# Reordering the ACT and DVE instruction streams in the drain after the slot loop (groups 7 to 10, chunks 2 and 3)

A Trainium2 kernel in raw Bass, reviewed for correctness before it was run.

## The reference

~~~python
import numpy as np
import jax
import jax.numpy as jnp
def _softmax(x, axis=-1):
    return jax.nn.softmax(x, axis=axis)
def _gelu(x):
    return jax.nn.gelu(x, approximate=True)
def _silu(x):
    return jax.nn.silu(x)
def _sigmoid(x):
    return jax.nn.sigmoid(x)
def _layernorm(x, axis=-1, eps=1e-05):
    m = jnp.mean(x, axis=axis, keepdims=True)
    v = jnp.var(x, axis=axis, keepdims=True)
    return (x - m) / jnp.sqrt(v + eps)
def _scatter_add(tgt, idx, src, axis=0):
    return tgt.at[idx].add(src)
def _segment_sum(src, seg, n):
    return jax.ops.segment_sum(src, seg, n)
kernel_name = 'mk_vit_tower_cls_d1_tok_img1024_r4_167cc9'
def setup_inputs(seed: int=0):
    np.random.seed(seed)
    _w = jnp.asarray
    def _rec_inputs():
        import jax
        import jax.numpy as jnp
        _rk = jax.random.key(seed)
        x = -0.00016672 + 0.999947 * jax.random.normal(jax.random.fold_in(_rk, 1), (32, 3, 96, 96), jnp.float32)
        cls_tok = 0.02 * jax.random.normal(jax.random.fold_in(_rk, 5), (1, 1, 256), jnp.float32)
        return (x, cls_tok)
    x, cls_tok = _rec_inputs()
    def _L0_tok_setup():
        import jax, jax.numpy as jnp
        import numpy as np
        IN_CH, P, EMB, IMG_H, IMG_W = (3, 16, 256, 96, 96)
        N_PATCH = IMG_H // P * (IMG_W // P)
        key = jax.random.key(seed)
        k1, k2, k3, k4, k5 = jax.random.split(key, 5)
        x = jax.random.normal(k1, (64, IN_CH, IMG_H, IMG_W), dtype=jnp.float32)
        W = jax.random.normal(k2, (P * P * IN_CH, EMB), dtype=jnp.float32) * 0.02
        b = jax.random.normal(k3, (EMB,), dtype=jnp.float32) * 0.02
        cls_token = jax.random.normal(k4, (1, 1, EMB), dtype=jnp.float32)
        pos_emb = jax.random.normal(k5, (N_PATCH + 1, EMB), dtype=jnp.float32)
        return {'x': x, 'W': W, 'b': b, 'cls_token': cls_token, 'pos_emb': pos_emb}
    _L0_tok_all = _L0_tok_setup()
    _L0_tok_in = {k: v for k, v in _L0_tok_all.items() if k in ('W', 'b', 'cls_token', 'pos_emb')}
    del _L0_tok_all
    def _L0_attn_setup():
        import jax, jax.numpy as jnp
        import numpy as np
        HIDDEN = 256
        NUM_HEADS = 16
        HEAD_DIM = HIDDEN // NUM_HEADS
        LN_EPS = 1e-05
        def layernorm(x, w, b, eps=LN_EPS):
            mu = jnp.mean(x, axis=-1, keepdims=True)
            var = jnp.mean(jnp.square(x - mu), axis=-1, keepdims=True)
            return (x - mu) * jax.lax.rsqrt(var + eps) * w + b
        key = jax.random.key(seed)
        ks = jax.random.split(key, 7)
        B, S = (4, 512)
        s_in = 1.0 / np.sqrt(HIDDEN)
        return {'hidden_states': jax.random.normal(ks[0], (B, S, HIDDEN), jnp.float32), 'qkv_w': jax.random.uniform(ks[1], (3 * HIDDEN, HIDDEN), jnp.float32, -s_in, s_in), 'qkv_b': jax.random.uniform(ks[2], (3 * HIDDEN,), jnp.float32, -s_in, s_in), 'o_w': jax.random.uniform(ks[3], (HIDDEN, HIDDEN), jnp.float32, -s_in, s_in), 'o_b': jax.random.uniform(ks[4], (HIDDEN,), jnp.float32, -s_in, s_in), 'q_norm_w': jnp.ones((HEAD_DIM,), jnp.float32), 'q_norm_b': jnp.zeros((HEAD_DIM,), jnp.float32), 'k_norm_w': jnp.ones((HEAD_DIM,), jnp.float32), 'k_norm_b': jnp.zeros((HEAD_DIM,), jnp.float32)}
    _L0_attn_all = _L0_attn_setup()
    _L0_attn_in = {k: v for k, v in _L0_attn_all.items() if k in ('qkv_w', 'qkv_b', 'o_w', 'o_b', 'q_norm_w', 'q_norm_b', 'k_norm_w', 'k_norm_b')}
    del _L0_attn_all
    def _L0_ffn_setup():
        import jax, jax.numpy as jnp
        import numpy as np
        DIM = 256
        HIDDEN = 768
        SCALE = 1.0 / 127.0
        def _dequant(w_int, dtype):
            return w_int.astype(dtype) * jnp.asarray(SCALE, dtype)
        key = jax.random.key(seed)
        k_x, k_g, k_u, k_d = jax.random.split(key, 4)
        x = jax.random.normal(k_x, (4, 512, DIM), dtype=jnp.float32)
        w_gate = jax.random.randint(k_g, (HIDDEN, DIM), -127, 128, dtype=jnp.int32)
        w_up = jax.random.randint(k_u, (HIDDEN, DIM), -127, 128, dtype=jnp.int32)
        w_down = jax.random.randint(k_d, (DIM, HIDDEN), -127, 128, dtype=jnp.int32)
        return {'x': x, 'w_gate': w_gate, 'w_up': w_up, 'w_down': w_down}
    _L0_ffn_all = _L0_ffn_setup()
    _L0_ffn_in = {k: v for k, v in _L0_ffn_all.items() if k in ('w_gate', 'w_up', 'w_down')}
    del _L0_ffn_all
    return {'x': x, 'cls_tok': cls_tok, 'L0_tok_W': _L0_tok_in['W'], 'L0_tok_b': _L0_tok_in['b'], 'L0_tok_cls_token': _L0_tok_in['cls_token'], 'L0_tok_pos_emb': _L0_tok_in['pos_emb'], 'L0_attn_qkv_w': _L0_attn_in['qkv_w'], 'L0_attn_qkv_b': _L0_attn_in['qkv_b'], 'L0_attn_o_w': _L0_attn_in['o_w'], 'L0_attn_o_b': _L0_attn_in['o_b'], 'L0_attn_q_norm_w': _L0_attn_in['q_norm_w'], 'L0_attn_q_norm_b': _L0_attn_in['q_norm_b'], 'L0_attn_k_norm_w': _L0_attn_in['k_norm_w'], 'L0_attn_k_norm_b': _L0_attn_in['k_norm_b'], 'L0_ffn_w_gate': _L0_ffn_in['w_gate'], 'L0_ffn_w_up': _L0_ffn_in['w_up'], 'L0_ffn_w_down': _L0_ffn_in['w_down']}
def reference(x, cls_tok, L0_tok_W, L0_tok_b, L0_tok_cls_token, L0_tok_pos_emb, L0_attn_qkv_w, L0_attn_qkv_b, L0_attn_o_w, L0_attn_o_b, L0_attn_q_norm_w, L0_attn_q_norm_b, L0_attn_k_norm_w, L0_attn_k_norm_b, L0_ffn_w_gate, L0_ffn_w_up, L0_ffn_w_down):
    import jax
    import jax.numpy as jnp
    def _L0_tok_ref(x, W, b, cls_token, pos_emb):
        import jax, jax.numpy as jnp
        import numpy as np
        IN_CH, P, EMB, IMG_H, IMG_W = (3, 16, 256, 96, 96)
        N_PATCH = IMG_H // P * (IMG_W // P)
        B, C, H, Wd = x.shape
        p = P
        xp = x.reshape(B, C, H // p, p, Wd // p, p)
        xp = jnp.transpose(xp, (0, 2, 4, 3, 5, 1)).reshape(B, -1, p * p * C)
        tok = jnp.einsum('bnf,fe->bne', xp, W) + b
        cls = jnp.broadcast_to(cls_token, (B, 1, tok.shape[-1]))
        out = jnp.concatenate([cls, tok], axis=1) + pos_emb
        return out
    def _L0_attn_ref(hidden_states, qkv_w, qkv_b, o_w, o_b, q_norm_w, q_norm_b, k_norm_w, k_norm_b):
        import jax, jax.numpy as jnp
        import numpy as np
        HIDDEN = 256
        NUM_HEADS = 16
        HEAD_DIM = HIDDEN // NUM_HEADS
        LN_EPS = 1e-05
        def layernorm(x, w, b, eps=LN_EPS):
            mu = jnp.mean(x, axis=-1, keepdims=True)
            var = jnp.mean(jnp.square(x - mu), axis=-1, keepdims=True)
            return (x - mu) * jax.lax.rsqrt(var + eps) * w + b
        B, S, _ = hidden_states.shape
        H, D = (NUM_HEADS, HEAD_DIM)
        qkv = hidden_states @ qkv_w.T + qkv_b
        q, k, v = jnp.split(qkv, 3, axis=-1)
        q = q.reshape(B, S, H, D)
        k = k.reshape(B, S, H, D)
        v = v.reshape(B, S, H, D)
        q = layernorm(q, q_norm_w, q_norm_b)
        k = layernorm(k, k_norm_w, k_norm_b)
        scale = 1.0 / np.sqrt(D).astype(np.float32)
        scores = jnp.einsum('bqhd,bkhd->bhqk', q, k) * scale
        weights = jax.nn.softmax(scores, axis=-1)
        attn = jnp.einsum('bhqk,bkhd->bqhd', weights, v)
        attn = attn.reshape(B, S, H * D)
        return attn @ o_w.T + o_b
    def _L0_ffn_ref(x, w_gate, w_up, w_down):
        import jax, jax.numpy as jnp
        import numpy as np
        DIM = 256
        HIDDEN = 768
        SCALE = 1.0 / 127.0
        def _dequant(w_int, dtype):
            return w_int.astype(dtype) * jnp.asarray(SCALE, dtype)
        wg = _dequant(w_gate, x.dtype)
        wu = _dequant(w_up, x.dtype)
        wd = _dequant(w_down, x.dtype)
        gate = jnp.einsum('bsd,hd->bsh', x, wg)
        up = jnp.einsum('bsd,hd->bsh', x, wu)
        h = jax.nn.silu(gate) * up
        return jnp.einsum('bsh,dh->bsd', h, wd)
    h = _L0_tok_ref(x, L0_tok_W, L0_tok_b, L0_tok_cls_token, L0_tok_pos_emb)
    h = jnp.concatenate([jnp.broadcast_to(cls_tok, (h.shape[0], 1, h.shape[2])), h], axis=1)
    h = h + _L0_attn_ref(_layernorm(h, axis=-1), L0_attn_qkv_w, L0_attn_qkv_b, L0_attn_o_w, L0_attn_o_b, L0_attn_q_norm_w, L0_attn_q_norm_b, L0_attn_k_norm_w, L0_attn_k_norm_b)
    h = h + _L0_ffn_ref(_layernorm(h, axis=-1), L0_ffn_w_gate, L0_ffn_w_up, L0_ffn_w_down)
    return h
_drawn_inputs = setup_inputs
def setup_inputs(seed=0):
    import zlib
    import numpy as np
    out = dict(_drawn_inputs(seed))
    spreads = {'L0_attn_q_norm_w': (1.0, 0.2),
     'L0_attn_q_norm_b': (0.0, 0.45),
     'L0_attn_k_norm_w': (1.0, 0.6),
     'L0_attn_k_norm_b': (0.0, 0.8)}
    factors = {}
    for name, (base, spread) in spreads.items():
        noise = np.random.default_rng([zlib.crc32(name.encode()), seed]).standard_normal(out[name].shape)
        drawn = base * np.exp(spread * noise) if base else spread * noise
        out[name] = jnp.asarray(drawn.astype(out[name].dtype))
    for name, factor in factors.items():
        out[name] = (out[name] * factor).astype(out[name].dtype)
    return out
~~~

## The kernel before

This version passed the check below.

Parts that the change does not touch are left out, as marked.

~~~python
from contextlib import ExitStack
import concourse.bass as bass
from concourse import mybir
from concourse.alu_op_type import AluOpType as ALU
ACT = mybir.ActivationFunctionType
F32 = mybir.dt.float32
F16 = mybir.dt.float16
I32 = mybir.dt.int32
AX = mybir.AxisListType
P = 128
BANK = 512
IMAGES, CH, SIDE, PATCH = 32, 3, 96, 16
GRID = SIDE // PATCH
EMB = 256
KE = EMB // P
TOK = GRID * GRID + 2
TABLE = TOK + 2
FEAT = CH * PATCH * PATCH
KF = FEAT // P
HALF = PATCH // 2
GI = 3
GT = GI * TOK
NG = -(-IMAGES // GI)
LAST_ROWS = (IMAGES - GI * (NG - 1)) * TOK
XIMG = 16
XROWS = XIMG * GRID
XTILES = IMAGES // XIMG
HEADS, HD = 16, 16
QKV = 3 * EMB
SIDE_HEADS = P // TOK
CH_HEADS = P // HD
BLOCKS = GI * KE * SIDE_HEADS
SB = 2
PAIR = 2 * TOK
NPAIR = HEADS // 2
PT_IM = NPAIR * TOK
HID = 768
MT = HID // P
RING = 3
TAIL_RING = 4
CG = 2
NCH = -(-NG // CG)
LN_EPS = 1e-5
RSQRT_MAGIC = float(0x5F3759DF)
NEWTON_TURNS = 3
FFN_SLOT = 3
NEWTON_OPS = 3 * NEWTON_TURNS + 1
QUANT = 1.0 / 127.0
XSCALE = 2.0 ** 11
HSCALE = 2.0 ** -3
# ... lines 51 to 66 left out
def vit_kernel(nc, x, cls_tok, w_emb, b_emb, cls_token, pos_emb, qkv_w, qkv_b, o_w, o_b,
               qn_w, qn_b, kn_w, kn_b, w_gate, w_up, w_down, out):
    with ExitStack() as ctx:
        def sb(name, shape, dt=F32):
            return ctx.enter_context(nc.sbuf_tensor(name, shape, dt))
        def sem(name):
            return ctx.enter_context(nc.semaphore(name))
# ... lines 74 to 91 left out
        lnp = sb("lnp", [P, 4])
        par = sb("par", [P, SIDE_HEADS ** 2])
        qln = sb("qln", [P, 3, SIDE_HEADS])
        kln = sb("kln", [P, 3, SIDE_HEADS])
        bv = sb("bv", [P, EMB])
        mhalf = sb("mhalf", [P, 1])
# ... lines 98 to 111 left out
        v2 = sb("v2", [PAIR, 2, GI, 2 * HD, HEADS // 2])
        qh = sb("qh", [P, KE, GI, SIDE_HEADS, TOK])
        kh = sb("kh", [P, KE * SIDE_HEADS, GT])
        prob = sb("prob", [P, 2, BLOCKS, TOK])
        smax = sb("smax", [P, 2, BLOCKS])
# ... lines 117 to 139 left out
        def bank(name):
            return ctx.enter_context(nc.psum_tensor(name, [P, BANK], F32))
        score_ps = ctx.enter_context(nc.psum_tensor("score_ps", [P, SB, BANK], F32))
        spare_ps = ctx.enter_context(nc.psum_tensor("spare_ps", [P, 2, BANK], F32))
# ... lines 144 to 183 left out
        FW_SETS = MT * KE
        FW_BATCH = 4
        QKT_EVACS = 2 * SIDE_HEADS
        PT_SPLIT = PT_IM + GT
        XCUT_FIRST = 2
        ACT_CUTS = 4
        XT_WP = 3
        XT_BATCHES = KF * (GRID // XT_WP)
        W_BATCHES = (QKV // P) * KE // 4 + KE * KE // 4
        AHEAD = 2
        LOOP_SLOT = FFN_SLOT + 2
        steady = (NG - AHEAD - LOOP_SLOT) // 2
        assert LOOP_SLOT + 2 * steady == NG - AHEAD and NCH * CG == NG + 1
        g0, g1, g2, g3 = (Group(0, n) for n in range(4))
        g7, g8, g9, g10 = (Group(0, NG - n) for n in (4, 3, 2, 1))
        c2, c3, c4, c5 = (Chunk(0, FFN_SLOT + 2 * (NCH - n)) for n in (4, 3, 2, 1))
        def tail_tile(c, m):
            return c.n * MT + m - (c3.n * MT + MT // 2) if isinstance(c.n, int) else -1
# ... lines 202 to 207 left out
        def x2_bank(g):
            return {g7.n: emb_ps, g9.n: ptq_ps1, g10.n: ptq_ps1}.get(g.n, out_ps) if isinstance(g.n, int) else out_ps
        def acc_bank(c):
            return score_ps[:, 0] if in_tail(c, 0) and c.n == c5.n else acc_ps
# ... lines 212 to 221 left out
        FIRST_XS = LOOP_SLOT + AHEAD
# ... lines 223 to 241 left out
        PIECES = 5
        def kh_slots(j):
            second = SIDE_HEADS + (j + 1) % SIDE_HEADS
            return slice(j, second + 1, second - j)
        def half_patches(t, f):
# ... lines 247 to 259 left out
        def _(sp):
# ... lines 261 to 296 left out
            slots(sp, slot)
            move_v(g10)
            for c in range(NCH):
                sp.wait_ge(acc_free, c + 2)
# ... lines 301 to 305 left out
        def _(pool):
# ... lines 307 to 412 left out
            slots(pool, slot)
            norm_qk(g10)
            low_hidden(c3, 0)
            norm_probs(g9)
            low_hidden(c3, 1)
            rstd_of_residual(g8)
            low_hidden(c3, 2)
            keep_residual(g8)
            low_hidden(c3, 3)
            norm_probs(g10)
            low_hidden(c3, 4)
            rstd_of_residual(g9)
            low_hidden(c3, 5)
            keep_residual(g9)
            rstd_of_residual(g10)
            low_hidden(c4, 0)
            low_hidden(c4, 1)
            keep_residual(g10)
            for m in range(2, MT):
                low_hidden(c4, m)
# ... lines 433 to 435 left out
        def _(pe):
# ... lines 437 to 519 left out
            def scores(g):
# ... lines 521 to 528 left out
                for a in range(KE):
                    for im in range(GI):
                        bank, at = divmod((im * KE + a) * SIDE_HEADS, BLOCKS // SB)
                        mm = pe.matmul(score_ps[0:GT, bank, at * TOK:(at + SIDE_HEADS) * TOK],
                                       qh[:, a, im].rearrange("p i q -> p (i q)"),
                                       kh[:, a * SIDE_HEADS:(a + 1) * SIDE_HEADS, im * TOK:(im + 1) * TOK], start=True, stop=True)
                mm.then_inc(scores_done, 1)
            def turn_probs(g):
# ... lines 537 to 542 left out
                for w in range(BLOCKS // 2):
                    im, of_im = divmod(w, SIDE_HEADS)
                    rows = PAIR if of_im == 1 else GT
                    at = im * PT_IM + (0, GT, GT + PAIR)[of_im]
# ... lines 547 to 577 left out
            def turn_xn2(g):
# ... lines 579 to 581 left out
                if x2_bank(g) is ptq_ps1:
                    pe.wait_ge(pt_evac, 2 * NG)
                    pe.wait_ge(x2lo_done, g9.n)
                for k in range(KE):
                    mm = pe.transpose(x2_bank(g)[:, k * GT:(k + 1) * GT], xn2[0:GT, k * P:(k + 1) * P], ident[0:GT, 0:GT])
                mm.then_inc(x2t_done, 1)
            def gate_up(c, m):
                if not c.real:
                    return
                T = CG * GT
# ... lines 592 to 710 left out
            turn_probs(g8)
            scores(g9)
            down(c2, 5)
            attend(g8)
            turn_xn2(g7)
            project_out(g8)
            gate_up(c3, 0)
            turn_qk(g10)
            gate_up(c3, 1)
            down(c3, 0)
            gate_up(c3, 2)
            scores(g10)
            down(c3, 1)
            gate_up(c3, 3)
            turn_probs(g9)
            turn_xn2(g8)
            down(c3, 2)
            gate_up(c3, 4)
            attend(g9)
            down(c3, 3)
            project_out(g9)
            gate_up(c3, 5)
            turn_probs(g10)
            down(c3, 4)
            turn_xn2(g9)
            attend(g10)
            down(c3, 5)
            project_out(g10)
            gate_up(c4, 0)
            gate_up(c4, 1)
            gate_up(c4, 2)
            gate_up(c4, 3)
            turn_xn2(g10)
            down(c4, 0)
            gate_up(c4, 4)
# ... lines 746 to 754 left out
        def _(act):
# ... lines 756 to 784 left out
            def evac_pt(g):
# ... lines 786 to 788 left out
                    act.wait_ge(v2_free, g.n + 2)
                for b in range(2):
                    act.wait_ge(pt_done, 2 * g.n + b + 1)
                    cols = slice(PT_SPLIT) if b == 0 else slice(PT_SPLIT, GI * PT_IM)
                    nc.scalar.copy(pt[:, cols], (ptq_ps0, ptq_ps1)[b][0:PAIR, 0:(PT_SPLIT, GI * PT_IM - PT_SPLIT)[b]]).then_inc(pt_evac, 1)
            def exponentials(g):
                if not g.real:
                    return
                act.wait_ge(sub_done, g.n + 1)
                view = prob[0:GT, g.buf].rearrange("p b k -> p (b k)")
                nc.scalar.activation(view, view, ACT.Exp, scale=float(HD) ** -0.5).then_inc(exp_done, 1)
            def evac_ot(g):
                if not g.real:
                    return
                if positive(g.n):
                    act.wait_ge(o_done, g.n)
                act.wait_ge(v2_free, g.n + 3)
                nc.scalar.copy(ot[:], out_ps[:, 0:KE * GT].rearrange("p (k t) -> p k t", k=KE)).then_inc(ot_evac, 1)
            def evac_x1t(g):
                if not g.real:
                    return
                act.wait_ge(x1t_done, g.n + 1)
                nc.scalar.copy(x1t[:, g.buf], emb_ps[:, 0:KE * GT].rearrange("p (k t) -> p k t", k=KE)).then_inc(x1t_evac, 1)
            def evac_kt(g, copies):
                if not g.real:
                    return
                for c in copies:
                    act.wait_ge(qkt_done, g.n + 1)
                    nc.scalar.activation(kh[:, kh_slots(c)], emb_ps[:, KE * GT:2 * KE * GT].rearrange("p (a t) -> p a t", a=KE),
                                         ACT.Identity, bias=kln[:, 2, c:c + 1], scale=kln[:, 1, c:c + 1]).then_inc(qkt_evac, 1)
            def evac_qt(g, copies):
                if not g.real:
                    return
                for c in copies:
                    act.wait_ge(qkt_done, g.n + 1)
                    nc.scalar.activation(qh[:, :, :, c], emb_ps[:, 0:KE * GT].rearrange("p (a i t) -> p a i t", a=KE, i=GI),
                                         ACT.Identity, bias=qln[:, 2, c:c + 1], scale=qln[:, 1, c:c + 1]).then_inc(qkt_evac, 1)
            def squares(g):
                if not g.real:
                    return
                act.wait_ge(qk_ready, g.n + 1)
                if positive(g.n):
                    act.wait_ge(ss_done, g.n)
                nc.scalar.activation(sq[0:GT], qk[0:GT, g.buf], ACT.Square).then_inc(sq_done, 1)
            def high_x2(g):
                if not g.real:
                    return
                act.wait_ge(x2t_done, g.n + 1)
                nc.scalar.copy(x2hi[:, :, bass.ds(g.n * GT, GT)], x2_bank(g)[:, 0:KE * GT].rearrange("p (k t) -> p k t", k=KE)).then_inc(x2hi_done, 1)
            def tanh_gate(c, m):
                if not c.real:
                    return
                T = CG * GT
                act.wait_ge(gu_done, c.n * MT + m + 1)
                nc.scalar.activation(th[:, ring(c, m), 0:T], gu_bank(c, m)[:, 0:T], ACT.Tanh, scale=0.5 * QUANT / XSCALE).then_inc(tanh_done, 1)
            def high_hidden(c, m):
                if not c.real:
                    return
                T = CG * GT
                act.wait_ge(gu_free, c.n * MT + m + 2)
                nc.scalar.copy(hhi[:, ring(c, m), 0:T], hf[:, ring(c, m), 0:T]).then_inc(hhi_done, 1)
            def slot(i, s):
                c, first = Chunk(i, s), s % 2 == 1
                load_xs(Group(i, s + 3))
                if not first:
                    tanh_gate(c, 3)
                high_x2(Group(i, s - 2))
                evac_pt(Group(i, s - 1))
                if not first:
                    high_hidden(c, 3)
                if s == 0:
                    exponentials(g0)
                if 0 <= s < 3:
                    evac_ffn_weights(ffn_batches(s)[:-1])
                if s > 0:
                    evac_x1t(Group(i, s + 2))
                if s < FFN_SLOT:
                    evac_ot(Group(i, s - 1))
                    if s > 0:
                        evac_ffn_weights(ffn_batches(s)[-1:])
                        exponentials(Group(i, s))
                    evac_kt(Group(i, s + 1), range(SIDE_HEADS))
                    if s == 0:
                        squares(g2)
                    evac_qt(Group(i, s + 1), range(SIDE_HEADS))
                    if s == 0:
                        evac_ffn_weights(ffn_batches(s)[-1:])
                else:
                    tanh_gate(c, 0 if first else 4)
                    exponentials(Group(i, s))
                    high_hidden(c, 0 if first else 4)
                    evac_ot(Group(i, s - 1))
                    evac_kt(Group(i, s + 1), range(SIDE_HEADS))
                    tanh_gate(c, 1 if first else 5)
                    evac_qt(Group(i, s + 1), range(SIDE_HEADS))
                if s > 0:
                    squares(Group(i, s + 2))
                high_hidden(c, 1 if first else 5)
                if first:
                    tanh_gate(c, 2)
                    high_hidden(c, 2)
            def evac_ffn_weights(batches):
                last = 3 * FW_SETS // FW_BATCH - 1
                for b in batches:
                    done = {last - 1: acc_free, last: gu_free}.get(b, fwt_evac)
                    act.wait_ge(fwt_done, b + 1)
                    w, n = divmod(b * FW_BATCH, FW_SETS)
                    src = spare_ps[:, b % 2].bitcast(F16)[:, 0:FW_BATCH * P]
                    if w < 2:
                        dst = (wgt, wut)[w].rearrange("p k (m c) -> p m k c", c=P)[:, n // KE:(n + FW_BATCH) // KE]
                        nc.scalar.copy(dst, src.rearrange("p (m k c) -> p m k c", k=KE, c=P)).then_inc(done, 1)
                    else:
                        for q in range(FW_BATCH):
                            k, m = divmod(n + q, MT)
                            cp = nc.scalar.copy(wdt[:, m, k * P:(k + 1) * P], src[:, q * P:(q + 1) * P])
                        cp.then_inc(done, 1)
            cut_x(1, range(ACT_CUTS // 2))
            evac_x1t(g0)
            evac_x1t(g1)
            squares(g0)
            cut_x(1, range(ACT_CUTS // 2, ACT_CUTS))
            evac_x(range(XT_BATCHES, XT_BATCHES + 2 * XCUT_FIRST))
            act.wait_ge(qln_ready, 4)
            evac_kt(g0, range(SIDE_HEADS))
            evac_qt(g0, range(SIDE_HEADS))
            evac_x(range(XT_BATCHES + 2 * XCUT_FIRST, 2 * XT_BATCHES))
            for m in range(4, 6):
                act.wait_ge(wt_done, m + 1)
                nc.scalar.copy(wo[:, m - 4], (ptq_ps0, ptq_ps1)[m % 2][:, 0:EMB]).then_inc(wt_evac, 1)
            evac_x1t(g2)
            slots(act, slot)
            evac_pt(g8)
            evac_ot(g8)
            high_x2(g7)
            tanh_gate(c3, 0)
            high_hidden(c3, 0)
            evac_kt(g10, range(SIDE_HEADS - 1))
            tanh_gate(c3, 1)
            exponentials(g9)
            evac_kt(g10, range(SIDE_HEADS - 1, SIDE_HEADS))
            evac_qt(g10, range(SIDE_HEADS))
            high_hidden(c3, 1)
            tanh_gate(c3, 2)
            high_hidden(c3, 2)
            tanh_gate(c3, 3)
            evac_pt(g9)
            high_x2(g8)
            high_hidden(c3, 3)
            exponentials(g10)
            tanh_gate(c3, 4)
            evac_ot(g9)
            high_hidden(c3, 4)
            tanh_gate(c3, 5)
            evac_pt(g10)
            high_hidden(c3, 5)
            high_x2(g9)
            evac_ot(g10)
            tiles = [(c4, m) for m in range(MT)] + [(c5, m) for m in range(c5.tiles)]
            tanh_gate(*tiles[0])
            for n, tile in enumerate(tiles):
                if n + 1 < len(tiles):
                    tanh_gate(*tiles[n + 1])
                if n == 2:
                    high_x2(g10)
                high_hidden(*tile)
            act.wait_ge(xs_loaded[NG % 2], 16 * xs_turns(Group(0, NG)))
        @block.vector
        def _(dve):
            dve.wait_ge(ident_ready, 1)
            nc.vector.tensor_copy(ident16[:], ident[:]).then_inc(ident16_ready, 1)
            nc.vector.memset(par[:], 0.0).then_inc(par_ready, 1)
            dve.wait_ge(par_ready, 1)
            nc.vector.tensor_reduce(par[:, 0:CH_HEADS], ident.rearrange("p (r d) -> p r d", d=HD), AX.X, ALU.add).then_inc(par_ready, 1)
            dve.wait_ge(par_ready, 2)
            nc.vector.tensor_reduce(qln[:, 0], par.rearrange("p (i j) -> p i j", j=SIDE_HEADS), AX.X, ALU.add).then_inc(par_ready, 1)
            nc.vector.tensor_reduce(kln[:, 0], par.rearrange("p (i j) -> p j i", j=SIDE_HEADS), AX.X, ALU.add).then_inc(par_ready, 1)
            for f in range(KF):
                dve.wait_ge(x_loaded[0][f // 2], 16)
                nc.vector.tensor_copy(xcut_at(f), half_patches(0, f)).then_inc(xcut_ready[0], 1)
            def evac_x(batches):
                for n in (b for b in batches if dve_evacuates(b)):
                    dve.wait_ge(xt_done, n + 1)
                    nc.vector.tensor_copy(x_patches(n), x_turned(n)).then_inc(xt_evac_dve, 1)
            evac_x(range(XT_BATCHES))
            dve.wait_ge(tok_turned, 1)
            nc.vector.tensor_copy(tok_add[0:GT], out_ps[0:GT, 0:EMB]).then_inc(tok_added, 1)
            dve.wait_ge(wt_evac, 4)
            for k in range(KE):
                nc.vector.tensor_reduce(wmean[:, k], wqkv[:, k, 0:2 * EMB].rearrange("p (h d) -> p h d", d=HD), AX.X, ALU.add).then_inc(means_done, 1)
            for k in range(KE):
                dve.wait_ge(means_done, KE + k)
                nc.vector.tensor_scalar(wmean[:, k], wmean[:, k], 1.0 / HD, None, ALU.mult).then_inc(means_done, 1)
                dve.wait_ge(means_done, KE + k + 1)
                view = wqkv[:, k, 0:2 * EMB].rearrange("p (h d) -> p h d", d=HD)
                nc.vector.tensor_tensor(view, view, wmean[:, k].unsqueeze(2).to_broadcast([P, 2 * HEADS, HD]), ALU.subtract).then_inc(qkv_w_centred, 1)
            dve.wait_ge(tok_added, 1)
            def centre_bias():
                dve.wait_ge(rows_loaded, 16 * 2)
                bview = bqkv[0:GT, 0:2 * EMB].rearrange("p (h d) -> p h d", d=HD)
                nc.vector.tensor_reduce(bmean[0:GT], bview, AX.X, ALU.add).then_inc(bmeans_done, 1)
                dve.wait_ge(bmeans_done, 1)
                nc.vector.tensor_scalar(bmean[0:GT], bmean[0:GT], 1.0 / HD, None, ALU.mult).then_inc(bmeans_done, 1)
                dve.wait_ge(bmeans_done, 2)
                nc.vector.tensor_tensor(bview, bview, bmean[0:GT].unsqueeze(2).to_broadcast([GT, 2 * HEADS, HD]), ALU.subtract).then_inc(qkv_w_centred, 1)
                dve.wait_ge(qkv_w_centred, KE + 1)
            def pair_v_bias():
                for to, of in pair_order(bv[0:GT], bqkv[0:GT, 2 * EMB:QKV]):
                    nc.vector.tensor_copy(to, of).then_inc(bv_ready, 1)
                dve.wait_ge(bv_ready, PIECES)
            def place_ln_params():
                dve.wait_ge(cols_loaded, 16 * 4)
                dve.wait_ge(par_ready, 4)
                for side, ln in enumerate((qln, kln)):
                    for n in range(2):
                        nc.vector.tensor_scalar(ln[:, 1 + n], ln[:, 0], lnp[:, 2 * side + n:2 * side + n + 1], None, ALU.mult).then_inc(qln_ready, 1)
            def shift_scores(g):
                if not g.real:
                    return
                view = score_ps[0:GT, :, 0:BLOCKS // SB * TOK].rearrange("p j (b k) -> p j b k", k=TOK)
                largest = smax[0:GT, g.buf].rearrange("p (j b) -> p j b", j=SB)
                dve.wait_ge(scores_done, g.n + 1)
                nc.vector.tensor_reduce(largest, view, AX.X, ALU.max).then_inc(max_done, 1)
                dve.wait_ge(max_done, g.n + 1)
                if positive(g.n - 1):
                    dve.wait_ge(pt_done, 2 * (g.n - 1))
                nc.vector.tensor_tensor(prob[0:GT, g.buf].rearrange("p (j b) k -> p j b k", j=SB), view,
                                        largest.unsqueeze(3).to_broadcast([GT, SB, BLOCKS // SB, TOK]),
                                        ALU.subtract).then_inc(sub_done, 1)
            def cast_ffn_weight(w):
                dve.wait_ge(ffn_loaded[w], 16)
                nc.vector.tensor_copy(w16[:, w], wraw[:, w]).then_inc(w16_ready, 1)
            def embed_tokens(g):
                if not g.real:
                    return
                dve.wait_ge(emb_done, g.n + 1)
                if positive(g.n - 1):
                    dve.wait_ge(res_ready, g.n - 1)
                nc.vector.tensor_tensor(h_emb[0:GT, g.buf], emb_bank(g)[0:GT, 0:EMB], tok_add[0:GT], ALU.add).then_inc(h_ready, 1)
                dve.wait_ge(h_ready, g.n + 1)
                nc.vector.bn_stats(stats1[0:GT, g.buf], h_emb[0:GT, g.buf]).then_inc(stats1_done, 1)
            def token_variance(g):
                if not g.real:
                    return
                nc.vector.bn_aggr(mv1[0:GT, g.buf], stats1[0:GT, g.buf]).then_inc(mv1_done, 1)
                dve.wait_ge(mv1_done, g.n + 1)
                nc.vector.tensor_scalar(ve1[0:GT, g.buf:g.buf + 1], mv1[0:GT, g.buf, 1:2], LN_EPS, None, ALU.add).then_inc(ve1_done, 1)
            def sum_probs(g):
                if not g.real:
                    return
                dve.wait_ge(exp_done, g.n + 1)
                nc.vector.tensor_reduce(ssum[0:GT, g.buf], prob[0:GT, g.buf], AX.X, ALU.add).then_inc(sum_done, 1)
                dve.wait_ge(sum_done, g.n + 1)
                nc.vector.reciprocal(rsum[0:GT, g.buf], ssum[0:GT, g.buf]).then_inc(rsum_done, 1)
            def norm_tokens(g):
                if not g.real:
                    return
                dve.wait_ge(rstd1_done, g.n + 1)
                if positive(g.n - 1):
                    dve.wait_ge(x1t_done, g.n - 1)
                nc.vector.tensor_scalar(xn1[0:GT, g.buf], h_emb[0:GT, g.buf], mv1[0:GT, g.buf, 0:1], rstd1[0:GT, g.buf:g.buf + 1],
                                        ALU.subtract, ALU.mult).then_inc(xn1_done, 1)
            def add_attention(g):
                if not g.real:
                    return
                dve.wait_ge(o_done, g.n + 1)
                dve.wait_ge(res_ready, g.n + 1)
                if positive(g.n):
                    dve.wait_ge(h2_kept, g.n)
                nc.vector.tensor_tensor(hcur[0:GT], out_ps[0:GT, 0:EMB], h2[0:GT, g.n], ALU.add).then_inc(h2_ready, 1)
                dve.wait_ge(h2_ready, g.n + 1)
                nc.vector.bn_stats(stats2[0:GT], hcur[0:GT]).then_inc(stats2_done, 1)
            def residual_variance(g):
                if not g.real:
                    return
# ... lines 1063 to 1084 left out
                                        bv[0:GT].rearrange("p (c q d) -> p q c d", q=2, d=HD), ALU.add).then_inc(v_ready, 1)
            def sum_squares(g):
                if not g.real:
                    return
                dve.wait_ge(sq_done, g.n + 1)
                nc.vector.tensor_reduce(ss[0:GT, g.buf], sq[0:GT].rearrange("p (h d) -> p h d", d=HD), AX.X, ALU.add).then_inc(ss_done, 1)
            def variance_qk(g):
                if not g.real:
                    return
                dve.wait_ge(ss_done, g.n + 1)
                nc.vector.tensor_scalar(ve_qk[0:GT], ss[0:GT, g.buf], 1.0 / HD, LN_EPS, ALU.mult, ALU.add).then_inc(ve_qk_done, 1)
            def guess_rstd(g):
                if not g.real:
                    return
                y, half = rstd_qk[0:GT, g.buf], newton[0:GT]
                dve.wait_ge(ve_qk_done, g.n + 1)
                if positive(g.n - 1):
                    dve.wait_ge(qkn_done, g.n - 1)
                nc.vector.tensor_scalar(half.bitcast(I32), ve_qk[0:GT].bitcast(I32), 1, None, ALU.arith_shift_right).then_inc(newton_done, 1)
                dve.wait_ge(newton_done, g.n * NEWTON_OPS + 1)
                nc.vector.tensor_scalar(y.bitcast(I32), half.bitcast(I32), -1.0, RSQRT_MAGIC, ALU.mult, ALU.add).then_inc(newton_done, 1)
            def newton_turn(g, t):
                if not g.real:
                    return
                y, half = rstd_qk[0:GT, g.buf], newton[0:GT]
                count = g.n * NEWTON_OPS + 3 * t + 2
                dve.wait_ge(newton_done, count)
                nc.vector.scalar_tensor_tensor(out=half, in0=y, scalar=-0.5, in1=y, op0=ALU.mult, op1=ALU.mult).then_inc(newton_done, 1)
                dve.wait_ge(newton_done, count + 1)
                nc.vector.tensor_tensor(half, half, ve_qk[0:GT], ALU.mult).then_inc(newton_done, 1)
                dve.wait_ge(newton_done, count + 2)
                nc.vector.scalar_tensor_tensor(out=y, in0=half, scalar=1.5, in1=y, op0=ALU.add, op1=ALU.mult)\
                    .then_inc(newton_done if t < NEWTON_TURNS - 1 else rstd_qk_done, 1)
            def low_x2(g):
                if not g.real:
                    return
                dve.wait_ge(x2hi_done, g.n + 1)
                nc.vector.tensor_tensor(x2lo[:, :, bass.ds(g.n * GT, GT)], x2_bank(g)[:, 0:KE * GT].rearrange("p (k t) -> p k t", k=KE),
                                        x2hi[:, :, bass.ds(g.n * GT, GT)], ALU.subtract).then_inc(x2lo_done, 1)
            def hidden(c, m):
                if not c.real:
                    return
                n, T = c.n * MT + m, CG * GT
                dve.wait_ge(tanh_done, n + 1)
                nc.vector.scalar_tensor_tensor(out=th[:, ring(c, m), 0:T], in0=th[:, ring(c, m), 0:T], scalar=1.0, in1=gu_bank(c, m)[:, 0:T],
                                               op0=ALU.add, op1=ALU.mult).then_inc(gated_done, 1)
                dve.wait_ge(gated_done, n + 1)
                nc.vector.scalar_tensor_tensor(out=hf[:, ring(c, m), 0:T], in0=gu_bank(c, m)[:, T:2 * T], scalar=0.5 * (QUANT / XSCALE) ** 2 * HSCALE,
                                               in1=th[:, ring(c, m), 0:T], op0=ALU.mult, op1=ALU.mult).then_inc(gu_free, 1)
            def add_ffn(c):
                if not c.real:
                    return
                dve.wait_ge(down_done, c.n * MT + c.tiles)
                dve.wait_ge(h2_kept, c.n * CG + c.groups)
                for q in range(c.groups):
                    row = h2[0:GT, c.n * CG + q]
                    y = nc.vector.scalar_tensor_tensor(out=row, in0=acc_bank(c)[0:GT, q * EMB:(q + 1) * EMB], scalar=QUANT / HSCALE,
                                                       in1=row, op0=ALU.mult, op1=ALU.add)
                y.then_inc(acc_free, 1)
            def slot(i, s):
                embedded, attended = Group(i, s + 2), Group(i, s - 1)
                c, first = Chunk(i, s), s % 2 == 1
                if s > 0:
                    if s > 1:
                        embed_tokens(embedded)
                    if first:
                        low_x2(Group(i, s - 2))
                    if s > 1 and embedded.real:
                        dve.wait_ge(stats1_done, embedded.n + 1)
                    newton_turn(Group(i, s + 1), 0)
                    if s > 1:
                        token_variance(embedded)
                    newton_turn(Group(i, s + 1), 1)
                    if s > 1:
                        norm_tokens(embedded)
                    if not first:
                        hidden(c, 3)
                        low_x2(Group(i, s - 2))
                    newton_turn(Group(i, s + 1), 2)
                shift_scores(Group(i, s))
                if 0 <= s < 2:
                    cast_ffn_weight(s + 1)
                hidden(c, 0 if first else 4)
                if first:
                    add_ffn(Chunk(i, s - 2))
                sum_probs(Group(i, s))
                bias_qk(embedded)
                hidden(c, 1 if first else 5)
                bias_v(embedded)
                if s == 0:
                    embed_tokens(g3)
                    dve.wait_ge(stats1_done, g3.n + 1)
                    token_variance(g3)
                add_attention(attended)
                if attended.real:
                    dve.wait_ge(stats2_done, attended.n + 1)
                sum_squares(embedded)
                residual_variance(attended)
                if first:
                    hidden(c, 2)
                variance_qk(embedded)
                guess_rstd(embedded)
                if s == 0:
                    norm_tokens(g3)
                norm_residual(attended)
            for g in (g0, g1):
                embed_tokens(g)
                dve.wait_ge(stats1_done, g.n + 1)
                token_variance(g)
                norm_tokens(g)
            centre_bias()
            bias_qk(g0)
            pair_v_bias()
            bias_v(g0)
            sum_squares(g0)
            variance_qk(g0)
            guess_rstd(g0)
            for t in range(NEWTON_TURNS):
                newton_turn(g0, t)
            bias_qk(g1)
            bias_v(g1)
            place_ln_params()
            embed_tokens(g2)
            dve.wait_ge(stats1_done, g2.n + 1)
            token_variance(g2)
            evac_x(range(XT_BATCHES, XTILES * XT_BATCHES))
            norm_tokens(g2)
            sum_squares(g1)
            variance_qk(g1)
            guess_rstd(g1)
            for t in range(NEWTON_TURNS):
                newton_turn(g1, t)
            cast_ffn_weight(0)
            slots(dve, slot)
            newton_turn(g10, 0)
            low_x2(g7)
            newton_turn(g10, 1)
            newton_turn(g10, 2)
            shift_scores(g9)
            hidden(c3, 0)
            add_attention(g8)
            dve.wait_ge(stats2_done, g8.n + 1)
            hidden(c3, 1)
            residual_variance(g8)
            add_ffn(c2)
            sum_probs(g9)
            hidden(c3, 2)
            norm_residual(g8)
            shift_scores(g10)
            hidden(c3, 3)
            low_x2(g8)
            sum_probs(g10)
            hidden(c3, 4)
            add_attention(g9)
            dve.wait_ge(stats2_done, g9.n + 1)
            residual_variance(g9)
            hidden(c3, 5)
            norm_residual(g9)
            low_x2(g9)
            add_ffn(c3)
            add_attention(g10)
            dve.wait_ge(stats2_done, g10.n + 1)
            residual_variance(g10)
            hidden(c4, 0)
            norm_residual(g10)
            hidden(c4, 1)
            hidden(c4, 2)
            low_x2(g10)
            hidden(c4, 3)
            hidden(c4, 4)
            hidden(c4, 5)
            hidden(c5, 0)
            hidden(c5, 1)
            hidden(c5, 2)
            add_ffn(c4)
            add_ffn(c5)
_INS = ["x", "cls_tok", "L0_tok_W", "L0_tok_b", "L0_tok_cls_token", "L0_tok_pos_emb", "L0_attn_qkv_w", "L0_attn_qkv_b",
        "L0_attn_o_w", "L0_attn_o_b", "L0_attn_q_norm_w", "L0_attn_q_norm_b", "L0_attn_k_norm_w", "L0_attn_k_norm_b",
        "L0_ffn_w_gate", "L0_ffn_w_up", "L0_ffn_w_down"]
def kernel(**inputs):
    import numpy as _np
    import concourse.bacc as _bacc
    from concourse.bass_utils import run_bass_kernel_spmd as _run
    nc = _bacc.Bacc("TRN2", target_bir_lowering=False, num_devices=1)
    arrays, args = {}, []
    for name in _INS:
        a = _np.ascontiguousarray(inputs[name])
        arrays[f"in_{name}"] = a
        args.append(nc.dram_tensor(f"in_{name}", a.shape, mybir.dt.from_np(a.dtype), kind="ExternalInput").ap())
    args.append(nc.dram_tensor("out_0", (IMAGES, TOK, EMB), F32, kind="ExternalOutput").ap())
    vit_kernel(nc, *args)
    r = _run(nc, [arrays], core_ids=[0])
    return r.results[0]["out_0"]
~~~

## The change

After the software-pipelined slots, the kernel drains the last groups through attention while the FFN works on chunks 2 to 5. The change reschedules that drain. ACT copies the first K replicas of group 10 and runs the exponentials of group 9 earlier. DVE groups two Newton turns, sums the probabilities of group 9 sooner, and moves the chunk 2 residual update behind the normalisation of group 8. The arithmetic is unchanged; only the issue order on two engines differs, to shorten the path through attention.

~~~diff
--- before.py
+++ after.py
@@ -920,12 +920,12 @@
             evac_pt(g8)
             evac_ot(g8)
             high_x2(g7)
             tanh_gate(c3, 0)
+            evac_kt(g10, range(SIDE_HEADS - 1))
             high_hidden(c3, 0)
-            evac_kt(g10, range(SIDE_HEADS - 1))
+            exponentials(g9)
             tanh_gate(c3, 1)
-            exponentials(g9)
             evac_kt(g10, range(SIDE_HEADS - 1, SIDE_HEADS))
             evac_qt(g10, range(SIDE_HEADS))
             high_hidden(c3, 1)
             tanh_gate(c3, 2)
@@ -1216,21 +1216,21 @@
                 newton_turn(g1, t)
             cast_ffn_weight(0)
             slots(dve, slot)
             newton_turn(g10, 0)
+            newton_turn(g10, 1)
             low_x2(g7)
-            newton_turn(g10, 1)
             newton_turn(g10, 2)
             shift_scores(g9)
             hidden(c3, 0)
             add_attention(g8)
+            hidden(c3, 1)
+            sum_probs(g9)
             dve.wait_ge(stats2_done, g8.n + 1)
-            hidden(c3, 1)
             residual_variance(g8)
-            add_ffn(c2)
-            sum_probs(g9)
             hidden(c3, 2)
             norm_residual(g8)
+            add_ffn(c2)
             shift_scores(g10)
             hidden(c3, 3)
             low_x2(g8)
             sum_probs(g10)
~~~

## The check

The check is the build for the chip, then a run in the instruction-level simulator with its race detector on. The run must end, and the outputs must be finite and agree with the reference within bounds. The ways it can end:

A. it passes
B. a data race: two accesses to the same memory (SBUF, PSUM or DRAM) that nothing orders, a PSUM bank conflict among them
C. a semaphore race: a wait that different increments can meet, or an increment or clear that is not ordered with a wait and can change what the wait sees
D. deadlock or hang: instructions wait on each other for ever, whether the build finds the cycle, the simulator stops, or the run times out
E. NaN or inf turns up in an output or on the way
F. wrong values: finite, but they differ from the reference by more than the check allows
G. a read of memory that was never written or still holds another tile's data, or an access out of bounds
H. the build refuses the kernel: no space, an operand or instruction that the hardware rules do not allow, or a check of the builder such as low-precision accumulation
I. the chip stops the program with an error

## The review, before the run

Constants first. `NG` is 11, `NCH` is 6 and `MT` is 6. So g7 to g10 are groups 7 to 10, and c2, c3, c4, c5 are chunks 2 to 5. No address or operand changes, so the risk lies in order, semaphores and cross-engine cycles.

**ACT moves.**
- `evac_kt(g10, range(SIDE_HEADS - 1))` waits `qkt_done` >= 11, set by `turn_qk(g10)`. On PE that comes after `scores(g9)`, the last reader of `kh`, so overwriting `kh` is safe.
- Moving it ahead of `high_hidden(c3, 0)` closes no loop. `turn_qk(g10)` needs `gate_up(c3, 0)` issued and Pool's `norm_qk(g10)`. The latter needs `newton_turn(g10, 2)`, which precedes `hidden(c3, 0)` on DVE.
- `emb_ps` holds x2 of g7 before it holds q/k of g10. `gate_up(c3, 0)` consumes both halves of that x2, so it should already order `high_x2(g7)` and `low_x2(g7)` before `turn_qk(g10)`.
- `exponentials(g9)` waits `sub_done` >= 10, from `shift_scores(g9)`, which does not depend on the moved ACT work. Safe.

**DVE moves other than `add_ffn`.**
- Newton turns keep their order, and each waits its own `newton_done` count. `low_x2(g7)` still waits `x2hi_done` >= 8.
- `stats2_done` is still waited on directly before `residual_variance(g8)`.
- `sum_probs(g9)` waits `exp_done` >= 10. ACT reaches that exponential after `high_hidden(c3, 0)`, which needs only `hidden(c3, 0)`. No cycle.

**`add_ffn(c2)`: the place that deserves the least trust.** It reads the accumulator of chunk 2 and increments `acc_free`. `acc_bank` gives `score_ps[:, 0]` only for c5, so c2 and c3 share the one bank `acc_ps`. `down(c3, 0)` starts a new accumulation there and must wait for `add_ffn(c2)`.

The body of `down` is not shown, but the counts fit. ACT's weight evacuation adds 1 to `acc_free`, and chunks 0 and 1 add 2 more (in slots 5 and 7). `add_ffn(c2)` makes it 4. SP's `sp.wait_ge(acc_free, c + 2)` uses the same numbering. In the passing version nothing else orders the reuse: `hidden(c3, 0)` and `hidden(c3, 1)` both precede `add_ffn(c2)`, so the `down` inputs alone would leave a race. An explicit wait for 4 is therefore needed.

PE issues in order: `gate_up(c3, 1)`, `down(c3, 0)`, `gate_up(c3, 2)`. DVE now issues `hidden(c3, 2)`, `norm_residual(g8)`, `add_ffn(c2)`. The chain is:

1. `hidden(c3, 2)` waits `tanh_done` >= 21 (3*6+2+1).
2. `tanh_gate(c3, 2)` on ACT waits `gu_done` >= 21, from `gate_up(c3, 2)`.
3. `gate_up(c3, 2)` sits behind `down(c3, 0)` in PE's stream.
4. `down(c3, 0)` waits `acc_free` >= 4, from `add_ffn(c2)`.
5. `add_ffn(c2)` sits behind `hidden(c3, 2)` in DVE's stream.

This is a closed cycle through DVE, ACT and PE, with no other producer: `acc_free` stays at 3 and `gu_done` at 20. Before the change, `add_ffn(c2)` followed `hidden(c3, 1)`, whose `gate_up(c3, 1)` precedes `down(c3, 0)` on PE, so the chain ended. The steady slot also keeps `add_ffn(Chunk(i, s - 2))` before `hidden(c, 2)`.

A spare accumulator bank would break the cycle, but `acc_bank` rules it out. A missing wait in `down` would turn the failure into a PSUM race, which is unlikely given the passing baseline.

**Numerics and uninitialised reads.** Values and dtypes are untouched, and no buffer is read before its producer's semaphore in the shown code.

Chances: A 3%, B 3%, C 1%, D 91%, E 0.5%, F 0.5%, G 0.5%, H 0.3%, I 0.2%.

Forecast: D.

## The result

The version deadlocked.

~~~text
DeadlockException: Deadlock detected!
simulate(): machine quiescent with 47 timeline(s) still parked — deadlock:
  core 0 I-1505: parked on DeviceAcquire { device: Engine { engine: PE, component: WAIT_STAGE }, role: OTHER, parts: DeviceParts { mask: 65535, mode: 0 } }
  core 0 I-1505: parked on SemWait { wait: SyncWait { sync_type: semaphore, id: 197, ant_name: Some("acc_free"), wait_mode: sem_ge_imm, wait_value: Some(4), wait_reg: None }, receive_overhead_ns: 29 }
  core 0 I-1506: parked on DeviceAcquire { device: Engine { engine: PE, component: WAIT_STAGE }, role: OTHER, parts: DeviceParts { mask: 65535, mode: 0 } }
  core 0 I-1507: parked on DeviceAcquire { device: Engine { engine: PE, component: WAIT_STAGE }, role: OTHER, parts: DeviceParts { mask: 65535, mode: 0 } }
  core 0 I-1508: parked on DeviceAcquire { device: Engine { engine: PE, component: WAIT_STAGE }, role: OTHER, parts: DeviceParts { mask: 65535, mode: 0 } }
  core 0 I-1510: parked on DeviceAcquire { device: Engine { engine: PE, component: WAIT_STAGE }, role: OTHER, parts: DeviceParts { mask: 65535, mode: 0 } }
  core 0 I-1511: parked on DeviceAcquire { device: Engine { engine: PE, component: WAIT_STAGE }, role: OTHER, parts: DeviceParts { mask: 65535, mode: 0 } }
  core 0 I-1512: parked on DeviceAcquire { device: Engine { engine: PE, component: WAIT_STAGE }, role: OTHER, parts: DeviceParts { mask: 65535, mode: 0 } }
  core 0 I-1513: parked on DeviceAcquire { device: Engine { engine: PE, component: WAIT_STAGE }, role: OTHER, parts: DeviceParts { mask: 65535, mode: 0 } }
  core 0 I-168: parked on SemWait { wait: SyncWait { sync_type: semaphore, id: 197, ant_name: Some("acc_free"), wait_mode: sem_ge_imm, wait_value: Some(4), wait_reg: None }, receive_overhead_ns: 0 }
  core 0 I-2304: parked on SemWait { wait: SyncWait { sync_type: semaphore, id: 191, ant_name: Some("gu_done"), wait_mode: sem_ge_imm, wait_value: Some(21), wait_reg: None }, receive_overhead_ns: 8 }
  core 0 I-2306: parked on DeviceAcquire { device: Engine { engine: Activation, component: WAIT_STAGE }, role: OTHER, parts: DeviceParts { mask: 65535, mode: 0 } }
  core 0 I-2308: parked on DeviceAcquire { device: Engine { engine: Activation, component: WAIT
~~~

## The repair

A later version passed the same check. Against the failing version:

~~~diff
--- before.py
+++ after.py
@@ -1217,25 +1217,25 @@
             cast_ffn_weight(0)
             slots(dve, slot)
             newton_turn(g10, 0)
             newton_turn(g10, 1)
             low_x2(g7)
             newton_turn(g10, 2)
             shift_scores(g9)
             hidden(c3, 0)
             add_attention(g8)
+            add_ffn(c2)
             hidden(c3, 1)
             sum_probs(g9)
             dve.wait_ge(stats2_done, g8.n + 1)
             residual_variance(g8)
             hidden(c3, 2)
             norm_residual(g8)
-            add_ffn(c2)
             shift_scores(g10)
             hidden(c3, 3)
             low_x2(g8)
             sum_probs(g10)
             hidden(c3, 4)
             add_attention(g9)
             dve.wait_ge(stats2_done, g9.n + 1)
             residual_variance(g9)
             hidden(c3, 5)
~~~

## Which parts matter

Each of these was run through the same check:

- only the part of the repair at lines 1226 to 1226 (from `hidden(c3, 1)`) of the failing version: failed with a data race ("PsumBankConflict: PSUM bank conflict (core 0): DVE READ(spare_ps) and the earlier PE WRITE(spare_ps) both use PSUM bank 3, partitions 0-31, and nothing orders them: the earlier instruction is PE instruction #946 and engine DVE is only synchronized with PE instructions through #936. Two engines may not access one 2048-byte PSUM bank within the same 32-partition quadrant at the same time, reads included and whether or not their bytes overlap (here partitions 0-113 on PE and 0-113 on DVE): the bank is one single-ported RAM per partition and the hardware doe")
- only the part of the repair at lines 1232 to 1232 (from `add_ffn(c2)`) of the failing version: deadlocked, as before

## Why

**The fault.** The change moves `add_ffn(c2)` on DVE from before `hidden(c3, 2)` to after it. The three engines involved issue in this code order:

- PE: `gate_up(c3, 1)`, `down(c3, 0)`, `gate_up(c3, 2)`.
- ACT: `high_hidden(c3, 1)`, `tanh_gate(c3, 2)`.
- DVE: `hidden(c3, 1)`, `hidden(c3, 2)`, `norm_residual(g8)`, `add_ffn(c2)`.

**Counts.** `acc_free` gets 1 from ACT's weight evacuation and one each from `add_ffn` of chunks 0 and 1, in slots 5 and 7. That makes 3. The slots run from 0 to 8, so chunk 2's call is in the drain and would make it 4.

`gu_done` stands at 20 after `gate_up(c3, 0)` and `gate_up(c3, 1)`. `tanh_gate(c3, 2)` waits for 3*6+2+1 = 21, and `hidden(c3, 2)` waits for `tanh_done` 21.

**The cycle.**

1. PE holds at `down(c3, 0)` until `acc_free` reaches 4. `gate_up(c3, 2)` stands behind it.
2. ACT holds at `tanh_gate(c3, 2)` until that `gate_up` raises `gu_done` to 21.
3. DVE holds at `hidden(c3, 2)` until that tanh is done. `add_ffn(c2)`, the only source of the fourth `acc_free`, stands behind it.

The message agrees: a PE instruction is parked on `acc_free` with `wait_value: Some(4)`, and I-2304 on `gu_done` with `wait_value: Some(21)`. Of the code shown, only `tanh_gate` waits on `gu_done`. I-168, also parked on `acc_free` 4, matches SP's `sp.wait_ge(acc_free, c + 2)` at c = 2. It is a bystander.

**The repair.** It inserts `add_ffn(c2)` before `hidden(c3, 1)` and deletes the later call. The insertion opens the cycle. `add_ffn(c2)` waits for `down_done` 18, from chunk 2's last `down`, and for `h2_kept` 6. Neither depends on anything behind `down(c3, 0)`. This cures the fault, and the increment still follows the real read of the accumulator.

The runs of parts show that both lines are needed.

- **Insertion alone:** `add_ffn(c2)` runs twice, and the run fails with a PSUM bank conflict. The second call's own waits are already met. `hidden(c3, 2)` in front of it puts its read after `down(c3, 0)`, but nothing shown orders that read against the writes of `down(c3, 1)` and later ones to the same accumulator. It would also add what chunk 3 has accumulated by then to chunk 2's residual rows and raise `acc_free` once too often. That the reported DVE read is this second call is inferred. The weight evacuation frees `acc_free` after batch 7, which sits in `spare_ps[:, 1]`, so `acc_ps` is probably that bank.
- **Deletion alone:** nobody supplies the fourth `acc_free`, and the run deadlocks.

**What is unrelated.** The passing version keeps all the ACT moves, the Newton grouping, and the earlier `hidden(c3, 1)` and `sum_probs(g9)`. None of them causes the fault.

**Not settled.** The body of `down` is left out, so tying PE's parked instruction to `down(c3, 0)` rests on the value 4 and the code order. The printed message breaks off before any DVE wait. By the same chain, a call directly before `hidden(c3, 2)` should also be enough; not run.

## On a chip

It would hang on a chip too, since the cycle lies in the semaphore waits and in each engine's issue order, not in a rule of the checker. The Trainium skill's PSUM page has ScalarE and VectorE queues as strict FIFO and matmuls in program order, and its page on debugging hangs lists an unsatisfiable set of semaphore waits as a cause of hangs.

## The review in hindsight

The forecast was right, and the printed message shows two waits of the five-step chain, PE's on `acc_free` and the one on `gu_done`; it breaks off before DVE's. The deciding step was placing both halves in code order: "`gate_up(c3, 2)` sits behind `down(c3, 0)` in PE's stream" and "`add_ffn(c2)` sits behind `hidden(c3, 2)` in DVE's stream". Its predicted stall, `acc_free` stuck at 3 and `gu_done` at 20, fits the parked waits for 4 and 21.

The body of `down` was not visible. The review derived its wait from two shown facts: `acc_bank` gives chunks 2 and 3 the same bank, and the baseline's passing result needs something to order that reuse. It also compared the drain with the steady slot, noting that `add_ffn(Chunk(i, s - 2))` stands before `hidden(c, 2)` there; it stands before `hidden(c, 1)` too. The repair gives the drain's call that same relative place. No real flaw shows in the argument.

## What to carry to other kernels

When a call that frees a shared buffer is moved later on one engine, list every wait it now stands behind. Follow each one to its producer, and on through that producer's own waits, and check whether any producer on the way is queued, on its own engine, behind the instruction that waits for the free. When moving such a call, insert and delete together: here the insertion alone ran into a bank conflict and the deletion alone deadlocked. Compare the drain's order with the steady loop's, which often shows which order is required.
